# A change to a kernel

A Trainium2 kernel in raw Bass. Each change is traced through the code before it is run; then its result is given, and at the end why.

## The inputs

From the reference program:

~~~python
kernel_name = 'mk_gnn_resnorm_d4_gnn_r32_8e0280'
~~~

The reference program's inputs, by name, type and shape:

~~~text
x: float32 [3125, 256]
src: int32 [53125]
dst: int32 [53125]
edge_attr_128: float32 [53125, 128]
edge_type_16: int32 [53125]
L0_gnn_W1: float32 [256, 128]
L0_gnn_a1: float32 [1, 256]
L0_gnn_W2: float32 [256, 128]
L0_gnn_a2: float32 [1, 256]
L1_gnn_relvectors: float32 [16, 256]
L1_gnn_w_ih: float32 [768, 256]
L1_gnn_w_hh: float32 [768, 256]
L1_gnn_b_ih: float32 [768]
L1_gnn_b_hh: float32 [768]
L2_gnn_W: float32 [256, 256]
L2_gnn_b: float32 [256]
L2_gnn_mag_w: float32 [1, 256]
L2_gnn_mag_b: float32 [1]
L2_gnn_attn_w: float32 [1, 512]
L3_gnn_Wq1: float32 [256, 256]
L3_gnn_bq1: float32 [256]
L3_gnn_Wk1: float32 [256, 256]
L3_gnn_bk1: float32 [256]
L3_gnn_Wv1: float32 [256, 256]
L3_gnn_bv1: float32 [256]
L3_gnn_We1: float32 [128, 256]
L3_gnn_be1: float32 [256]
L3_gnn_Ws1: float32 [256, 256]
L3_gnn_bs1: float32 [256]
L3_gnn_Wq2: float32 [256, 256]
L3_gnn_bq2: float32 [256]
L3_gnn_Wk2: float32 [256, 256]
L3_gnn_bk2: float32 [256]
L3_gnn_Wv2: float32 [256, 256]
L3_gnn_bv2: float32 [256]
L3_gnn_We2: float32 [128, 256]
L3_gnn_be2: float32 [256]
L3_gnn_Ws2: float32 [256, 256]
L3_gnn_bs2: float32 [256]
~~~

## The kernel

This version passes the check below. Parts that the changes do not touch are left out, as marked.

~~~python
from contextlib import ExitStack
import concourse.bass as bass
from concourse import mybir
F32 = mybir.dt.float32
I32 = mybir.dt.int32
BF16 = mybir.dt.bfloat16
ALU = mybir.AluOpType
ACT = mybir.ActivationFunctionType
AX = mybir.AxisListType.X
P = 128
N, F = 3125, 256
E = 53125
NT = -(-N // P)
NP = NT * P
GRP = 5
NG = NT // GRP
# ... lines 17 to 31 left out
NB = 16
# ... lines 33 to 35 left out
LHW = 260
KVW = 256 + LHW
# ... lines 38 to 50 left out
class Chain:
    def __init__(self, eng, sem):
        self.eng, self.sem, self.n = eng, sem, 0
    def __call__(self, ins):
        self.n += 1
        ins.then_inc(self.sem, 1)
        self.eng.wait_ge(self.sem, self.n)
def graph_layers(nc, a, out):
    ctx = ExitStack()
    with ctx:
# ... lines 61 to 67 left out
        def sem(name):
            phase_sems.append(nc.alloc_semaphore(name=name))
            return phase_sems[-1]
# ... lines 71 to 94 left out
        H = room[:, :, 0:F]
# ... lines 96 to 112 left out
        small = sb("small", [P, 3, 16, GRP])
# ... lines 114 to 129 left out
        def group(t, i):
            return t[:, i * GRP:(i + 1) * GRP, :]
# ... lines 132 to 145 left out
        X = held(first_layers, "X", [P, NT, F])
# ... lines 147 to 179 left out
        def start_up():
            ld_x = [sem(f"ld_x{i}") for i in range(NG)]
            names = ("ld_w ld_d ld_s padded consts pads less_ready counted summed row_ready row_spread wprod_ready w_ready packed pk_out starts_ready starts_out starts_in "
                     "tiles_in tables_ready t_ready t_taken lo_ready lo_out u_in u_ready u_out u_back xt_ready xt_taken h_ready h_taken dve pool")
            (ld_w, ld_d, ld_s, padded, consts, pads, less_ready, counted, summed, row_ready, row_spread, wprod_ready, w_ready, packed, pk_out, starts_ready, starts_out, starts_in,
             tiles_in, tables_ready, t_ready, t_taken, lo_ready, lo_out, u_in, u_ready, u_out, u_back, xt_ready, xt_taken, h_ready, h_taken, dv, pl) = [sem("up_" + n) for n in names.split()]
            h_out = [sem(f"up_h_out{u}") for u in range(2)]
            with ExitStack() as scope:
# ... lines 188 to 219 left out
                with nc.Block() as block:
                    @block.sync
                    def _(sp):
# ... lines 223 to 227 left out
                        for i in range(NG):
                            tiles = slice(i * GRP, min(NT - 1, (i + 1) * GRP))
                            sp.dma_start(X[:, tiles, :], a["x"][tiles.start * P:tiles.stop * P, :].rearrange("(t p) f -> p t f", p=P)).then_inc(ld_x[i], 16)
                        sp.dma_start(X[0:TAIL, NT - 1, :], a["x"][(NT - 1) * P:N, :]).then_inc(ld_x[NG - 1], 16)
# ... lines 232 to 277 left out
                    def _(dve):
                        step = Chain(dve, dv)
# ... lines 280 to 282 left out
                        nc.vector.memset(X[:, NT - 1, :], 0.0).then_inc(padded, 1)
# ... lines 284 to 291 left out
                        for q in range(4):
                            for m in range(6):
                                last = nc.vector.tensor_scalar(less[:, q, m, :], blk_b[:, :], float(q * 6 + m + 1), None, ALU.is_lt)
                            last.then_inc(less_ready, 1)
# ... lines 296 to 365 left out
                    def _(pe):
                        def transposes(t):
# ... lines 368 to 371 left out
                            for k in range(2):
                                mm = nc.tensor.transpose(PS[6 + t % 2][:, k * P:(k + 1) * P], X[:, t, k * P:(k + 1) * P], ident[:, :])
# ... lines 374 to 404 left out
                    def _(act):
# ... lines 406 to 414 left out
                        for n in range(2):
                            for lr in range(2):
                                act.wait_ge(wprod_ready, 2 * n + lr + 1)
                                c = F + n + (0 if lr else 2)
                                for half in range(2):
                                    part = wprod[:, 2 * n + lr, half, :]
                                    last = nc.scalar.activation(part, part, ACT.Copy, accum_out=w0[:, half, c:c + 1])
                        last.then_inc(w_ready, 1)
# ... lines 423 to 435 left out
        def moments(dve, step, rows, q):
            stats = small[:, q, 8:14, :].rearrange("p a n -> p (a n)").rearrange("p (n a) -> p n a", n=GRP)
            mv = small[:, q, 14:16, :].rearrange("p a n -> p (a n)").rearrange("p (n a) -> p n a", n=GRP)
            for n in range(GRP):
                last = nc.vector.bn_stats(stats[:, n, :], rows[:, n, :])
            step(last)
            for n in range(GRP):
                last = nc.vector.bn_aggr(mv[:, n, :], stats[:, n, :])
            step(last)
            return nc.vector.tensor_scalar(small[:, q, 1, :], mv[:, :, 1], 1.0e-5, None, ALU.add)
        def normalize(step, out_rows, rows, q):
            mv = small[:, q, 14:16, :].rearrange("p a n -> p (a n)").rearrange("p (n a) -> p n a", n=GRP)
            step(nc.vector.reciprocal(small[:, q, 3, :], small[:, q, 2, :]))
            for n in range(GRP):
                last = nc.vector.tensor_scalar(out_rows[:, n, :], rows[:, n, :], mv[:, n, 0:1], small[:, q, 3, n:n + 1], ALU.subtract, ALU.mult)
            return last
# ... lines 452 to 459 left out
        RA = 32
# ... lines 461 to 465 left out
        def aggregate0():
            names = "lo_in0 lo_in1 lo_in2 lo_in3 oht_ready oh_ready z_terms z_ready w_ready rows_ready products added dve act".split()
            lo_in0, lo_in1, lo_in2, lo_in3, oht_ready, oh_ready, z_terms, z_ready, w_ready, rows_ready, products, added, dv, ac = [
                sem("a0_" + n) for n in names]
            lo_in = (lo_in0, lo_in1, lo_in2, lo_in3)
            oht_out = [sem(f"a0_oht_out{u}") for u in range(3)]
            ends_in, d_in, c_ready, c_out, c_in, f_ready, f_out, f_in = [sem("seg_" + n) for n in "ends_in d_in c_ready c_out c_in f_ready f_out f_in".split()]
# ... lines 473 to 480 left out
            with ExitStack() as scope:
# ... lines 482 to 486 left out
                with nc.Block() as block:
# ... lines 488 to 495 left out
                    def _(sp):
                        def segments(part):
                            if part == 0:
# ... lines 499 to 503 left out
                            elif part == 1:
# ... lines 505 to 507 left out
                            elif part == 2:
# ... lines 509 to 512 left out
                            elif part == 3:
                                sp.wait_ge(f_ready, 1)
                                for n in range(2):
                                    sp.dma_start(f_tab[n, :].rearrange("(b i) -> i b", i=NB), all_c[n * R:n * R + NB, :], allow_slow_non_contiguous=True).then_inc(f_out, 16)
                            elif part == 4:
# ... lines 518 to 531 left out
                    def _(dve):
                        step = Chain(dve, dv)
# ... lines 534 to 569 left out
                        def penalties(b):
# ... lines 571 to 575 left out
                            for n in (b, b + 1):
                                last = nc.vector.tensor_tensor_scan(pen_row[:, n, :], nextB[:, n, :], dB[:, n, :], 0.0, ALU.mult, ALU.max)
                            step(last)
                            nc.vector.tensor_scalar(pen_row[:, some, :], pen_row[:, some, :], BIG, -BIG, ALU.mult, ALU.add)
                        def segments(part):
                            if part == 0:
# ... lines 582 to 588 left out
                            elif part == 1:
# ... lines 590 to 593 left out
                                dve.sem_inc(f_ready, 1)
                            elif part == 2:
                                dve.wait_ge(f_in, 32)
                                step(nc.vector.memset(pen_tile[:, :, :, :, :], -BIG))
                                for n in range(2):
                                    for h in range(H3):
                                        last = nc.vector.tensor_copy(pen_tile[:, n, :, h, 1 - n:NB + 1 - n], c0[:, n, :].rearrange("o (b i) -> o b i", i=NB))
                                step(last)
# ... lines 602 to 607 left out
                        for g in range(NH):
                            blocks = tile_ints(block_i, g * HB, HB, mybir.EngineType.DVE, NT - 1)
                            add_window(4 * g, blocks)
                            if g + 1 < NH:
                                one_hots(g + 1)
                            add_window(4 * g + 1, blocks)
                            if g + 1 < NH:
                                logits(g + 1)
                            if g + 3 < NH:
                                one_hots_of_places(g + 3)
                            add_window(4 * g + 2, blocks)
                            add_window(4 * g + 3, blocks)
                            if 13 <= g < 20:
                                same_node(4 * (g - 13))
                            if 23 <= g < 37:
                                penalties(2 * (g - 23))
# ... lines 624 to 629 stand in the diff
                            s0 = g * HB % RA
                            act.wait_ge(z_ready, g + 1)
                            nc.scalar.activation(grow[:, s0:s0 + HB, F:F + 2], z[:, g % 2, :, :], ACT.Exp, scale=-1.0).then_inc(w_ready, 1)
                            act.wait_ge(w_ready, g + 1)
                            for u in range(HB):
                                for h in range(2):
                                    part = grow[:, s0 + u, h * P:(h + 1) * P]
                                    last = nc.scalar.activation(part, part, ACT.Copy, scale=grow[:, s0 + u, F + h:F + h + 1])
                                last.then_inc(rows_ready, 1)
                    @block.tensor
                    def _(pe):
                        def terms(g):
                            blocks = tile_ints(block_i, g * HB, HB, mybir.EngineType.PE, NT - 1)
                            pe.wait_ge(oht_ready, g + 1)
                            if g >= 2:
                                pe.wait_ge(z_ready, g - 1)
# ... lines 646 to 657 left out
                        def second(r, turn):
                            t, n = 2 * r + 1, window_no(r) + 1
                            pe.wait_ge(rows_ready, t + 1)
                            rows_of, ones_of = grow[:, t % RA, :], oh[:, t // HB % 2, t % HB, :]
                            if last_of_batch(r):
                                pe.wait_ge(added, n - WINS + 1)
                                nc.tensor.matmul(own_window_of(0, r, F + 2), ones_of, rows_of, start=True, stop=True, skip_group_check=True).then_inc(products, 1)
                            else:
                                nc.tensor.matmul(window_by_turn(0, r, turn, F + 2), ones_of, rows_of, start=False, stop=True, skip_group_check=True).then_inc(products, 1)
                        terms(0)
                        terms(1)
                        for r in range(PAIRS):
                            if r % 4 == 0:
                                turn = turns(r, 4)
                            if r % PB == 0:
                                first(r)
                            if not last_of_batch(r):
                                first(r + 1)
                            second(r, turn[r % 4])
                            if r % 4 == 1 and r // 4 + 2 < NH:
# ... lines 678 to 685 stand in the diff
                whh_r = held(scope, "whh_r", [P, 6, F])
                w2_r = held(scope, "w2_r", [P, 2, F])
                atail = held(scope, "atail", [P, 2, ED])
                rows = held(scope, "rows_f0", [P, 3, GRP, F])
                low = held(scope, "low_f0", [P, 2, GRP, F])
                acc_zero, first_spread = sem("f0_acc_zero"), sem("f0_first_spread")
                with nc.Block() as block:
# ... lines 693 to 699 stand in the diff
                        step = Chain(dve, dv)
                        def shares(i):
# ... lines 702 to 707 stand in the diff
                                                         rden.unsqueeze(3).broadcast_to([P, GRP, 2, P]), ALU.mult))
# ... lines 709 to 721 stand in the diff
                                shares(i)
                            if 0 <= i - 1 < NG:
                                sums(i - 1)
                            if i >= 2:
                                norm(i - 2)
                            if i == 1:
                                dve.wait_ge(first_spread, 1)
                                nc.vector.tensor_scalar(not_first[:, :], PS[0][:, 0:NBT], iota_p[:, 0:1], None, ALU.not_equal)
                                dve.wait_ge(u_ready, 4)
                                by_tile = PS[6][:, 0:EU].rearrange("q (j p) -> q j p", j=J)
                                nc.vector.tensor_scalar(in_first[:, :].rearrange("q (p j) -> q j p", j=J), by_tile, iota_p[:, 0:1], None, ALU.is_le)
                                nc.vector.tensor_scalar(in_next[:, :].rearrange("q (p j) -> q j p", j=J), by_tile, iota_p[:, 0:1], None, ALU.is_gt)
                    @block.tensor
                    def _(pe):
                        nc.tensor.matmul(PS[0][:, 0:NBT], ones[0:1, :], first0[:, :], start=True, stop=True).then_inc(first_spread, 1)
                        for n in range(3):
# ... lines 738 to 751 left out
                                        mm = nc.tensor.transpose(PS[4 + n % 2][:, o * P:(o + 1) * P], rows_w[:, half * 3 + o, k * P:(k + 1) * P], ident[:, :])
                                    mm.then_inc(wt_ready, 1)
                                    n += 1
                        for k in range(2):
                            pe.wait_ge(wt_taken, n - 1)
                            for o in range(2):
                                mm = nc.tensor.transpose(PS[4 + n % 2][:, o * P:(o + 1) * P], w2_r[:, o, k * P:(k + 1) * P], ident[:, :])
                            mm.then_inc(wt_ready, 1)
                            n += 1
                    @block.scalar
                    def _(act):
                        def take_weights(n0, n1):
                            for n in range(n0, n1):
                                act.wait_ge(wt_ready, n + 1)
                                if n < 8:
                                    m, k, half = n // 4, n // 2 % 2, n % 2
# ... lines 768 to 781 stand in the diff
                                    nc.scalar.copy(table[:, :].rearrange("q (p j) -> q j p", j=J), PS[n + 1][:, 0:EU].rearrange("q (j p) -> q j p", j=J))
                            if 2 <= i < 5:
                                take_weights((i - 2) * 4, min(10, (i - 1) * 4))
                    @block.sync
                    def _(sp):
                        sp.dma_start(wih_r[:, :, :], a["L1_gnn_w_ih"].rearrange("(o p) k -> p o k", p=P)).then_inc(ld_w, 16)
                        sp.dma_start(whh_r[:, :, :], a["L1_gnn_w_hh"].rearrange("(o p) k -> p o k", p=P)).then_inc(ld_w, 16)
                        sp.dma_start(w2_r[:, :, :], a["L2_gnn_W"].rearrange("(o p) k -> p o k", p=P)).then_inc(ld_w, 16)
                        sp.dma_start(relr[:, :], a["L1_gnn_relvectors"]).then_inc(ld_w, 16)
                        for n in range(2):
                            sp.dma_start(bc_a2[:, n, :], a["L2_gnn_attn_w"][:, n * F:(n + 1) * F].broadcast_to([P, F])).then_inc(ld_x, 16)
                        sp.dma_start(bc_b2[:, 0:F], a["L2_gnn_b"].unsqueeze(0).broadcast_to([P, F])).then_inc(ld_x, 16)
                        sp.dma_start(bc_b2[:, F:F + 1], a["L2_gnn_mag_b"].unsqueeze(0).broadcast_to([P, 1])).then_inc(ld_x, 16)
                        for k in range(2):
                            sp.dma_start(w2T[:, k, F:F + 1], a["L2_gnn_mag_w"][0:1, k * P:(k + 1) * P].rearrange("a p -> p a"),
                                         allow_slow_non_contiguous=True).then_inc(ld_x, 16)
                        sp.dma_start(bc_t[:, :], a["L1_gnn_b_ih"].unsqueeze(0).broadcast_to([P, 768])).then_inc(ld_x, 16)
# ... lines 799 to 804 left out
                        for i in range(NG):
                            sp.wait_ge(x_ready, i + 1)
                            sp.dma_start(table_rows(x_tab, i), group(X, i)).then_inc(x_out, 16)
                        sp.wait_ge(tail_out, 32)
                        sp.wait_ge(ld_x, 16 * 8)
                        sp.wait_ge(x_out, NG * 16)
        def aggregate1():
            a_in = [sem(f"a1_a_in{u}") for u in range(3)]
            aT_out = [sem(f"a1_aT_out{u}") for u in range(3)]
            names = "oh_ready products added at_ready at_taken fix_in fix_out dve".split()
            oh_ready, products, added, at_ready, at_taken, fix_in, fix_out, dv = [sem("a1_" + n) for n in names]
            xt_ready, xt_taken, gh_ready, gh_taken = [sem("a1_" + n) for n in "xt_ready xt_taken gh_ready gh_taken".split()]
            gh_out = [sem(f"a1_gh_out{u}") for u in range(2)]
# ... lines 818 to 822 left out
            with ExitStack() as scope:
# ... lines 824 to 831 left out
                with nc.Block() as block:
# ... lines 833 to 868 left out
                    def _(dve):
# ... lines 870 to 898 left out
                        step = Chain(dve, dv)
# ... lines 900 to 928 left out
                    def _(pe):
# ... lines 930 to 937 left out
                        def hidden_transposes(n):
                            if n >= 1:
                                pe.wait_ge(gh_taken, n)
                            for k in range(2):
                                mm = nc.tensor.transpose(PS[5][:, F + k * P:F + (k + 1) * P], X[:, n, k * P:(k + 1) * P], ident[:, :])
# ... lines 943 to 972 left out
        def finish1():
            names = """c_ready c_taken xt_ready xt_taken mm_ready mm_taken sig_ready tanh_ask tanh_ready var_ready std_ready x_ready z_used t2_ready t2_taken
                       p2_ready p2_taken squared nrm_ready h_ready acc_zero dve act"""
            (c_ready, c_taken, xt_ready, xt_taken, mm_ready, mm_taken, sig_ready, tanh_ask, tanh_ready, var_ready, std_ready, x_ready, z_used, t2_ready, t2_taken,
             p2_ready, p2_taken, squared, nrm_ready, h_ready, acc_zero, dv, ac) = [sem("f1_" + n) for n in names.split()]
            gh_first, gh_rest, gh_n, h_out = [[sem(f"f1_{n}{u}") for u in range(2)] for n in ("gh_first", "gh_rest", "gh_n", "h_out")]
# ... lines 979 to 982 left out
            with ExitStack() as scope:
# ... lines 984 to 993 left out
                with nc.Block() as block:
                    @block.gpsimd
                    def _(pool):
                        for i in range(NG):
                            pool.wait_ge(xt_ready, (i + 1) * GRP)
                            nc.gpsimd.memset(group(acc, i), 0.0).then_inc(acc_zero, 1)
                    @block.sync
                    def _(sp):
# ... lines 1002 to 1008 left out
                        for i in range(NG + 2):
# ... lines 1010 to 1013 left out
                            if j >= 0:
                                sp.wait_ge(h_ready, j + 1)
                                sp.dma_start(table_rows(h2_tab, j)[:, :, 0:F], group(H, j)).then_inc(h_out[j % 2], 16)
# ... lines 1017 to 1020 left out
                    def _(pe):
# ... lines 1022 to 1045 left out
                        def turn(s):
                            if s == 0:
                                pe.wait_ge(c_taken, NC)
                            if s % GRP == 0:
                                pe.wait_ge(x_ready, s // GRP + 1)
                            if s >= 1:
                                pe.wait_ge(t2_taken, s)
                            for k in range(2):
                                mm = nc.tensor.transpose(PS[6][:, k * P:(k + 1) * P], X[:, s, k * P:(k + 1) * P], ident[:, :])
# ... lines 1055 to 1075 left out
                    def _(act):
# ... lines 1077 to 1097 left out
                        def magnitudes(j):
                            act.wait_ge(squared, (j + 1) * GRP)
                            nc.scalar.activation(small[:, j % 3, 5, :], ss[:, j % 2, :, 3], ACT.Sqrt)
                            nc.scalar.activation(small[:, j % 3, 4, :], ss[:, j % 2, :, 0], ACT.Sigmoid).then_inc(nrm_ready, 1)
# ... lines 1102 to 1104 left out
                        for k in range(STEPS1):
# ... lines 1106 to 1121 left out
                            if n == 3 and 0 <= i < NG:
                                act.wait_ge(var_ready, i + 1)
                                nc.scalar.activation(small[:, i % 3, 2, :], small[:, i % 3, 1, :], ACT.Sqrt).then_inc(std_ready, 1)
                    @block.vector
                    def _(dve):
                        step = Chain(dve, dv)
# ... lines 1128 to 1135 left out
                        def begin_gates(i):
                            r, _, n_i, n_h = (gates[:, i % 2, :, q * F:(q + 1) * F] for q in range(4))
                            if i >= 1:
                                dve.wait_ge(x_ready, i)
# ... lines 1140 to 1143 left out
                        def combine(i):
                            u, z = (gates[:, i % 2, :, q * F:(q + 1) * F] for q in range(2))
                            dve.wait_ge(tanh_ready, i + 1)
                            nc.vector.scalar_tensor_tensor(u, z, 1.0, group(X, i), ALU.add, ALU.mult)
# ... lines 1148 to 1150 left out
                            moments(dve, step, nn, i % 3).then_inc(var_ready, 1)
# ... lines 1152 to 1158 left out
                        def scale(j):
# ... lines 1160 to 1163 left out
                            step(nc.vector.tensor_scalar(small[:, q, 5, :], small[:, q, 5, :], 1.0e-12, None, ALU.max))
                            step(nc.vector.reciprocal(small[:, q, 6, :], small[:, q, 5, :]))
                            step(nc.vector.scalar_tensor_tensor(small[:, q, 7, :], small[:, q, 4, :], 1.5, small[:, q, 6, :], ALU.mult, ALU.mult))
                            factor = small[:, q, 7, :]
                            nc.vector.tensor_tensor(s_tab[:, tiles, 0:1], ss[:, j % 2, :, 2:3], factor.unsqueeze(2), ALU.mult)
                            nc.vector.tensor_tensor(lasts[:, j % 2, :, 1:2], ss[:, j % 2, :, 1:2], factor.unsqueeze(2), ALU.mult)
                            for n in range(GRP):
                                last = nc.vector.tensor_scalar(H[:, j * GRP + n, :], H[:, j * GRP + n, :], factor[:, n:n + 1], None, ALU.mult)
                            step(last)
                            dve.sem_inc(h_ready, 1)
                        step(nc.vector.memset(lasts[:, :, :, :], 1.0))
                        for k in range(STEPS1):
# ... lines 1176 to 1184 left out
                            if n == 3 and 0 <= i - 2 < NG:
                                scale(i - 2)
                            if n == 4 and 0 <= i < NG:
                                dve.wait_ge(std_ready, i + 1)
                                normalize(step, group(X, i), nn, i % 3).then_inc(x_ready, 1)
# ... lines 1190 to 1198 left out
        class RunningSoftmax:
            def __init__(self, scope, tag, heads, least):
                self.heads, self.least = heads, least
                names = "x_in tops_ready tops_in carries_ready carries_in fac_ready fac_exp max_ready max_in d_ready w_ready fm_in fm_taken rescaled"
                (self.x_in, self.tops_ready, self.tops_in, self.carries_ready, self.carries_in, self.fac_ready, self.fac_exp, self.max_ready, self.max_in,
                 self.d_ready, self.w_ready, self.fm_in, self.fm_taken, self.rescaled) = [sem(f"{tag}_{n}") for n in names.split()]
# ... lines 1205 to 1226 left out
            def pe(self, pe, b, part, scores_ready, count):
                if part == 0:
# ... lines 1229 to 1234 left out
                elif part == 1:
                    pe.wait_ge(self.tops_ready, b + 1)
                    nc.tensor.transpose(self.cells(self.tops[:, 1:2 * H3 * CELLS + 1])[:, :, 0:NB], self.run[:, P - 1:P], ident[:, :]).then_inc(self.tops_in, 1)
                elif part == 2:
                    pe.wait_ge(self.carries_ready, b + 1)
                    nc.tensor.transpose(self.car, self.into[:, :, :].rearrange("o h i -> o (h i)"), ident[0:1, 0:1]).then_inc(self.carries_in, 1)
                elif part == 3:
                    pe.wait_ge(self.max_ready, b + 1)
                    nc.tensor.transpose(self.max2, self.top[:, :], ident[:, :]).then_inc(self.max_in, 1)
                elif part == 5:
# ... lines 1245 to 1250 left out
            def dve(self, dve, step, b, part):
                heads, R = self.heads, H3 * NB
                if part == 0:
                    dve.wait_ge(self.x_in, b + 1)
                    nc.vector.tensor_tensor_scan(self.run[:, :], pen_next[:, b, :], self.x, -BIG, ALU.add, ALU.max).then_inc(self.tops_ready, 1)
                elif part == 1:
# ... lines 1257 to 1269 left out
                elif part == 2:
# ... lines 1271 to 1274 left out
                elif part == 3:
# ... lines 1276 to 1289 left out
        def aggregate2():
            names = "oht_in0 oht_in1 oht_in2 oh_ready terms_ready sums_done rows_ready products added zeroed dve".split()
            oht_in0, oht_in1, oht_in2, oh_ready, terms_ready, sums_done, rows_ready, products, added, zeroed, dv = [
                sem("a2_" + n) for n in names]
            oht_in = (oht_in0, oht_in1, oht_in2)
            with ExitStack() as scope:
# ... lines 1296 to 1302 left out
                with nc.Block() as block:
# ... lines 1304 to 1317 left out
                    def _(dve):
                        step = Chain(dve, dv)
# ... lines 1320 to 1332 left out
                        def rescale(c, block_of_first):
# ... lines 1334 to 1336 left out
                            part = acc[:, ds(block_of_first, 1), 0:F + 1].rearrange("p a c -> p (a c)")
                            nc.vector.tensor_tensor(part, part, sm.fm[:, :].broadcast_to([P, F + 1]), ALU.mult).then_inc(sm.rescaled, 1)
# ... lines 1339 to 1371 left out
                    def _(act):
                        for b in range(SLOTS):
# ... lines 1374 to 1376 left out
                            for j in range(8):
                                for t in range(c * NB + 2 * j, c * NB + 2 * j + 2):
                                    if 2 * j < weighed(c):
                                        row = grow[:, t % R2, 0:F + 1]
                                        nc.scalar.activation(row, row, ACT.Copy, scale=w[:, c % 2, t % NB:t % NB + 1]).then_inc(rows_ready, 1)
# ... lines 1382 to 1417 left out
        class Projection:
            def __init__(self, scope, layer, rows, onto):
                ln = str(layer)
                self.layer, self.rows, self.onto = ln, rows, onto
                names = "ld_w xt_ready xt_taken mm_ready mm_taken hi_ready mid_ready low_ready rest1_ready rest2_ready".split()
                (self.ld_w, self.xt_ready, self.xt_taken, self.mm_ready, self.mm_taken,
                 self.hi_ready, self.mid_ready, self.low_ready, self.rest1_ready, self.rest2_ready) = [sem(f"p3{ln}_{n}") for n in names]
                self.q = held(scope, f"q{ln}", [P, 2 * GRP, F])
                self.rest = held(scope, f"rest{ln}", [P, 4, F])
                self.out_done = [sem(f"p3{ln}_out{u}") for u in range(2)]
# ... lines 1428 to 1452 left out
            def turn(self, pe, t):
                if t >= 2:
                    pe.wait_ge(self.xt_taken, t - 1)
                for k in range(2):
                    mm = nc.tensor.transpose(PS[6 + t % 2][:, k * P:(k + 1) * P], self.rows[:, t, k * P:(k + 1) * P], ident[:, :])
# ... lines 1458 to 1474 left out
            def round_queries(self, act, t):
# ... lines 1476 to 1481 left out
                if 0 <= t - 2 < NT:
                    act.wait_ge(self.rest2_ready, t - 1)
                    nc.scalar.copy(Q3[:, t - 2, 2, :], self.rest[:, (t - 2) % 4, :]).then_inc(self.low_ready, 1)
            def query_rests(self, pool, t):
                if t < NT:
                    pool.wait_ge(self.hi_ready, t + 1)
                    if t >= 4:
                        pool.wait_ge(self.low_ready, t - 3)
# ... lines 1490 to 1516 left out
        def factors(step, q):
            mv = small[:, q, 14:16, :].rearrange("p a n -> p (a n)").rearrange("p (n a) -> p n a", n=GRP)
            step(nc.vector.reciprocal(small[:, q, 3, :], small[:, q, 2, :]))
            return nc.vector.scalar_tensor_tensor(small[:, q, 0, :], mv[:, :, 0], -1.0, small[:, q, 3, :], ALU.mult, ALU.mult)
        def finish2():
            early.close()
            h_ready, n_ready, t_ask, t_ready, var_ready, std_ready, f_ready, x_ready, x_out, dv, ac = [
                sem("f2_" + n) for n in "h_ready n_ready t_ask t_ready var_ready std_ready f_ready x_ready x_out dve act".split()]
            with ExitStack() as scope:
# ... lines 1526 to 1528 left out
                pr = Projection(scope, 1, X, None)
                acc_zero = sem("f2_acc_zero")
                with nc.Block() as block:
                    @block.gpsimd
                    def _(pool):
                        for i in range(NG):
                            pool.wait_ge(h_ready, i + 1)
                            nc.gpsimd.memset(group(acc, i), 0.0).then_inc(acc_zero, 1)
# ... lines 1537 to 1542 left out
                    def _(dve):
                        step = Chain(dve, dv)
                        def combine(i):
                            q, r = i % 3, hc[:, i % 3, :, :]
                            step(nc.vector.tensor_scalar(small[:, q, 6, :].unsqueeze(2), group(acc, i)[:, :, F:F + 1], 1.0e-10, None, ALU.add))
                            step(nc.vector.reciprocal(small[:, q, 7, :], small[:, q, 6, :]))
                            if i >= 3:
                                dve.wait_ge(x_ready, i - 2)
                            for n in range(GRP):
                                t = i * GRP + n
                                last = nc.vector.scalar_tensor_tensor(r[:, n, :], acc[:, t, 0:F], small[:, q, 7, n:n + 1], H[:, t, :], ALU.mult, ALU.add)
                            last.then_inc(h_ready, 1)
                        def squash(i):
                            q = i % 3
                            dve.wait_ge(n_ready, i + 1)
                            step(nc.vector.tensor_scalar(small[:, q, 5, :], small[:, q, 4, :], 1.0e-15, None, ALU.max))
                            dve.sem_inc(t_ask, 1)
                            step(nc.vector.reciprocal(small[:, q, 6, :], small[:, q, 5, :]))
                            dve.wait_ge(t_ready, i + 1)
                            step(nc.vector.tensor_tensor(small[:, q, 6, :], small[:, q, 6, :], small[:, q, 7, :], ALU.mult))
                            norm, fac = small[:, q, 5, :], small[:, q, 7, :]
                            step(nc.vector.tensor_tensor(norm, small[:, q, 6, :], small[:, q, 4, :], ALU.mult))
                            step(nc.vector.tensor_scalar(fac, norm, 1.0e-8, None, ALU.add))
                            step(nc.vector.reciprocal(small[:, q, 2, :], fac))
                            step(nc.vector.tensor_scalar(fac, small[:, q, 2, :], 0.95, -1.0, ALU.mult, ALU.add))
                            step(nc.vector.tensor_scalar(norm, norm, 0.95, None, ALU.is_gt))
                            step(nc.vector.tensor_tensor(fac, fac, norm, ALU.mult))
                            step(nc.vector.scalar_tensor_tensor(fac, fac, 1.0, small[:, q, 6, :], ALU.add, ALU.mult))
                            r = hc[:, q, :, :]
                            for n in range(GRP):
                                last = nc.vector.scalar_tensor_tensor(r[:, n, :], r[:, n, :], small[:, q, 7, n:n + 1], X[:, i * GRP + n, :], ALU.mult, ALU.add)
                            step(last)
                            moments(dve, step, r, q).then_inc(var_ready, 1)
                        def norm(i):
                            dve.wait_ge(std_ready, i + 1)
                            factors(step, i % 3).then_inc(f_ready, 1)
# ... lines 1579 to 1596 left out
                    def _(act):
# ... lines 1598 to 1601 left out
                        def squares(i):
                            act.wait_ge(h_ready, i + 1)
                            for n in range(GRP):
                                last = nc.scalar.activation(sq[:, n, :], hc[:, i % 3, n, :], ACT.Square, accum_out=ss[:, i % 3, n:n + 1])
                            step(last)
                            nc.scalar.activation(small[:, i % 3, 4, :], ss[:, i % 3, :], ACT.Sqrt).then_inc(n_ready, 1)
                        squares(0)
                        squares(1)
                        for i in range(NG + 2):
                            q = i % 3
                            if i < NG:
                                act.wait_ge(t_ask, i + 1)
                                nc.scalar.activation(small[:, q, 7, :], small[:, q, 5, :], ACT.Tanh).then_inc(t_ready, 1)
                            copies(i - 2, 0, 1)
                            if i < NG:
                                act.wait_ge(var_ready, i + 1)
                                nc.scalar.activation(small[:, q, 2, :], small[:, q, 1, :], ACT.Sqrt).then_inc(std_ready, 1)
                            copies(i - 2, 1, 2)
                            if i < NG:
                                act.wait_ge(f_ready, i + 1)
                                for n in range(GRP):
                                    last = nc.scalar.activation(X[:, i * GRP + n, :], hc[:, q, n, :], ACT.Identity, bias=small[:, q, 0, n:n + 1], scale=small[:, q, 3, n:n + 1])
                                last.then_inc(x_ready, 1)
# ... lines 1625 to 1634 left out
                    def _(pe):
                        def turn(t):
                            if t % GRP == 0:
                                pe.wait_ge(x_ready, t // GRP + 1)
# ... lines 1639 to 1646 left out
                    def _(sp):
                        pr.load(sp)
                        for i in range(NG):
                            sp.wait_ge(x_ready, i + 1)
                            sp.dma_start(table_rows(x_tab, i), group(X, i)).then_inc(x_out, 16)
# ... lines 1652 to 1655 left out
                        sp.wait_ge(x_out, NG * 16)
        UB = 40
# ... lines 1658 to 1660 left out
        OHS = 10
# ... lines 1662 to 1671 left out
        def attend(layer):
            tag = f"t{layer}"
            names = "oht_in0 oht_in1 oht_in2 at_in0 at_in1 at_in2 oh_ready e_ready filled q_ready q_used sums_done msg_ready act_ready products added zeroed k_added v_added dve act".split()
            (oht_in0, oht_in1, oht_in2, at_in0, at_in1, at_in2, oh_ready, e_ready, filled, q_ready, q_used, sums_done, msg_ready, act_ready,
             products, added, zeroed, k_added, v_added, dv, ac) = [sem(f"{tag}_{n}") for n in names]
            oht_in, at_in = (oht_in0, oht_in1, oht_in2), (at_in0, at_in1, at_in2)
            edge_pairs, place = edge_order()
            with ExitStack() as scope:
# ... lines 1680 to 1686 left out
                with nc.Block() as block:
# ... lines 1688 to 1701 left out
                    def _(sp):
                        for g in range(NH):
                            if g >= 3:
                                sp.wait_ge(e_ready, max(place[p] for p in range(4 * (g - 3), 4 * (g - 2))) + 1)
# ... lines 1706 to 1710 left out
                    def _(dve):
                        step = Chain(dve, dv)
                        def add_edge_terms(p):
                            s = 2 * p % UB
                            e = PS[place[p] % 2][:, :].rearrange("p (v f) -> p v f", v=2)
                            dve.wait_ge(e_ready, place[p] + 1)
# ... lines 1717 to 1719 left out
                            part = u_rows[:, s:s + 2, :, 0:C3]
                            nc.vector.tensor_tensor(part, part, e.rearrange("p v (h c) -> p v h c", h=H3), ALU.add).then_inc(v_added, 1)
# ... lines 1722 to 1736 left out
                        def weigh_first_heads(g):
# ... lines 1738 to 1741 left out
                            part, weights = u_rows[:, u:u + HB, 0:heads, 0:C3], u_rows[:, u:u + HB, 0:heads, C3:C3 + 1]
                            nc.vector.tensor_tensor(part, part, weights.broadcast_to([P, HB, heads, C3]), ALU.mult).then_inc(msg_ready, 1)
# ... lines 1744 to 1747 left out
                        def rescale(c, block_of_first):
# ... lines 1749 to 1751 left out
                            part = acc[:, ds(block_of_first, 1), 0:LHW].rearrange("p a (h c) -> p (a h) c", h=H3)
                            nc.vector.tensor_tensor(part, part, sm.fm[:, :].unsqueeze(2).broadcast_to([P, H3, C3 + 1]), ALU.mult).then_inc(sm.rescaled, 1)
# ... lines 1754 to 1799 left out
                    def _(act):
                        def fill(p):
                            u = 2 * p % UB
                            e = PS[place[p] % 2][:, :].rearrange("p (v f) -> p v f", v=2)
                            act.wait_ge(e_ready, place[p] + 1)
# ... lines 1805 to 1809 left out
                        def one_hots(q):
# ... lines 1811 to 1813 left out
                            for v in range(2):
                                last = nc.scalar.activation(pair[:, v, :], iota_n[:, :], ACT.Abs, bias=dlocT[:, 2 * q + v:2 * q + v + 1], scale=-1.0)
                            step(last)
                            nc.scalar.activation(pair, pair, ACT.Relu, bias=ones[:, 0:1], scale=-1.0).then_inc(oh_ready, 1)
                        def weights(b):
                            act.wait_ge(sm.d_ready, b + 1)
                            for i in range(0, tiles_of(b), HB):
                                u = (b * NB + i) % UB
                                last = nc.scalar.activation(u_rows[:, u:u + HB, :, C3:C3 + 1].rearrange("p v h a -> p v (h a)"),
                                                            sm.d[:, :].rearrange("p (h i) -> p i h", h=H3)[:, i:i + HB, :], ACT.Exp)
                            last.then_inc(sm.w_ready, 1)
# ... lines 1825 to 1828 left out
                        for p in range(STEPS):
# ... lines 1830 to 1836 left out
                            if 0 <= q < PAIRS:
# ... lines 1838 to 1840 left out
                                for t in range(2 * q, 2 * q + 2) if q < ACT_PAIRS else ():
                                    for h in range(DVE_HEADS, H3):
                                        part = u_rows[:, t % UB, h, 0:C3]
                                        last = nc.scalar.activation(part, part, ACT.Copy, scale=u_rows[:, t % UB, h, C3:C3 + 1])
                                    last.then_inc(act_ready, 1)
# ... lines 1846 to 1848 left out
                    def _(pe):
                        def edge_terms(p):
# ... lines 1851 to 1853 left out
                            if j >= 2:
                                last = edge_pairs[j - 2]
                                if plain(last):
                                    pe.wait_ge(v_added, plains(last) + 1)
                                else:
                                    pe.wait_ge(filled, last + 1 - plains(last))
# ... lines 1860 to 1862 left out
                            mm.then_inc(e_ready, 1)
# ... lines 1864 to 1890 left out
                        def second(r, turn):
# ... lines 1892 to 1894 left out
                            ones_of, rows_of = oh[:, t % OHS, :], kv[:, t % UB, F:KVW]
                            if last_of_batch(r):
                                pe.wait_ge(added, n - WINS + 1)
                                nc.tensor.matmul(own_window_of(4, r, LHW), ones_of, rows_of, start=True, stop=True, skip_group_check=True).then_inc(products, 1)
                            else:
                                nc.tensor.matmul(window_by_turn(4, r, turn, LHW), ones_of, rows_of, start=False, stop=True, skip_group_check=True).then_inc(products, 1)
# ... lines 1901 to 1925 left out
        def sums_by_head(step, i, q, den, r):
            sums = group(acc, i)[:, :, 0:LHW].rearrange("p n (h c) -> p n h c", h=H3)
            step(nc.vector.tensor_scalar(den[:, q, 0, :, :], sums[:, :, :, C3], 1.0e-16, None, ALU.add))
            step(nc.vector.reciprocal(den[:, q, 1, :, :], den[:, q, 0, :, :]))
            for n in range(GRP):
                last = nc.vector.tensor_tensor(r[:, n, :].rearrange("p (h c) -> p h c", h=H3), sums[:, n, :, 0:C3],
                                               den[:, q, 1, n, :].unsqueeze(2).broadcast_to([P, H3, C3]), ALU.mult)
            step(last)
        def between():
            ld = [sem(f"b_ld{i}") for i in range(NG)]
            ld_x = [sem(f"b_ld_x{u}") for u in range(2)]
            h_ready, dv = [sem("b_" + n) for n in "h_ready dve".split()]
            with ExitStack() as scope:
                skip = held(scope, "skip_b", [P, NT, F])
                rows = held(scope, "rows_b", [P, 2, GRP, F])
# ... lines 1941 to 1943 left out
                acc_zero = sem("b_acc_zero")
                with nc.Block() as block:
                    @block.gpsimd
                    def _(pool):
                        for i in range(NG):
                            pool.wait_ge(h_ready, i + 1)
                            nc.gpsimd.memset(group(acc, i), 0.0).then_inc(acc_zero, 1)
# ... lines 1951 to 1956 left out
                    def _(sp):
                        def rows_of_x(i):
                            sp.dma_start(xr[:, i % 2, :, :], table_rows(x_tab, i)).then_inc(ld_x[i % 2], 16)
                        sp.dma_start(group(skip, 0), table_rows(skip_tab, 0)).then_inc(ld[0], 16)
                        pr.load(sp)
                        for i in range(1, NG):
                            sp.dma_start(group(skip, i), table_rows(skip_tab, i)).then_inc(ld[i], 16)
# ... lines 1964 to 1974 left out
                    def _(dve):
                        step = Chain(dve, dv)
                        def rest(i):
                            q, r = i % 2, rows[:, i % 2, :, :]
                            sums_by_head(step, i, q, den, r)
                            dve.wait_ge(ld[i], 16)
                            step(nc.vector.tensor_tensor(r, r, group(skip, i), ALU.add))
                            nc.vector.tensor_scalar(group(H, i), r, 0.0, None, ALU.max).then_inc(h_ready, 1)
# ... lines 1983 to 2012 left out
        def last_rows():
            ld = [sem(f"l_ld{i}") for i in range(NG)]
            var_ready, std_ready, f_ready, y_ready, y_out, dv = [sem("l_" + n) for n in "var_ready std_ready f_ready y_ready y_out dve".split()]
            with ExitStack() as scope:
                skip = held(scope, "skip_l", [P, NT, F])
                rows = held(scope, "rows_l", [P, 3, GRP, F])
                den = held(scope, "den_l", [P, 2, 2, GRP, H3])
                with nc.Block() as block:
                    @block.sync
                    def _(sp):
                        for i in range(NG):
                            sp.dma_start(group(skip, i), table_rows(skip2_tab, i)).then_inc(ld[i], 16)
                        for i in range(NG - 1):
                            sp.wait_ge(y_ready, (i + 1) * GRP)
                            rows_of = slice(i * GRP * P, (i + 1) * GRP * P)
                            sp.dma_start(out[rows_of, :].rearrange("(t p) f -> p t f", p=P), group(H, i)).then_inc(y_out, 16)
# ... lines 2029 to 2035 left out
                    def _(dve):
                        step = Chain(dve, dv)
                        def rest(i):
                            r = rows[:, i % 3, :, :]
# ... lines 2040 to 2043 left out
                            step(nc.vector.tensor_tensor(r, r, group(skip, i), ALU.add))
                            moments(dve, step, r, i % 3).then_inc(var_ready, 1)
                        for i in range(NG + 1):
                            if i < NG:
                                rest(i)
                            if i >= 1:
                                dve.wait_ge(std_ready, i)
                                factors(step, (i - 1) % 3).then_inc(f_ready, 1)
                    @block.scalar
                    def _(act):
                        for i in range(NG + 1):
                            if i < NG:
                                act.wait_ge(var_ready, i + 1)
                                nc.scalar.activation(small[:, i % 3, 2, :], small[:, i % 3, 1, :], ACT.Sqrt).then_inc(std_ready, 1)
                            if i >= 1:
                                q = (i - 1) % 3
                                act.wait_ge(f_ready, i)
                                for n in range(GRP):
                                    nc.scalar.activation(H[:, (i - 1) * GRP + n, :], rows[:, q, n, :], ACT.Identity, bias=small[:, q, 0, n:n + 1], scale=small[:, q, 3, n:n + 1]
# ... lines 2063 to 2086 left out
~~~

## The check

Each version is built for the chip and then run in the instruction-level simulator with its race detector on. The run must end, and the outputs must be finite and agree with the reference within bounds. A version can fail by a data race, a semaphore race, a deadlock, NaN or inf, wrong values, a read of memory that it has not written, or a refusal by the build. The simulator fills memory that was never written with NaN and refuses most reads of bytes that still belong to an earlier tile.

## Change 1, to the kernel above

~~~diff
--- before.py
+++ after.py
@@ -624,6 +624,9 @@
                             at = {10: 0, 22: 1, 40: 2}.get(g)
                             if at is not None:
                                 segments(at)
+                            if 42 <= g < 52 and g % 2 == 0:
+                                rows_of = group(X, (g - 42) // 2)
+                                nc.vector.tensor_scalar(rows_of, rows_of, -1.0, None, ALU.add)
                     @block.scalar
                     def _(act):
                         for g in range(NH):
@@ -678,8 +681,8 @@
                                 terms(r // 4 + 2)
             gathers_done(ET, RA)
         def finish0():
-            low_ready, e_ready, var_ready, std_ready, x_ready, x_out, dv = [
-                sem("f0_" + n) for n in "low_ready e_ready var_ready std_ready x_ready x_out dve".split()]
+            low_ready, e_ready, onto_x, var_ready, std_ready, f_ready, x_ready, x_out, dv = [
+                sem("f0_" + n) for n in "low_ready e_ready onto_x var_ready std_ready f_ready x_ready x_out dve".split()]
             ld_w, ld_x, wt_ready, wt_taken, u_ready, u_taken, padded, tail_out = [sem("f0w_" + n) for n in "ld_w ld_x wt_ready wt_taken u_ready u_taken padded tail_out".split()]
             with ExitStack() as scope:
                 wih_r = held(scope, "wih_r", [P, 6, F])
@@ -693,7 +696,9 @@
                     @block.gpsimd
                     def _(pool):
                         for i in range(NG):
-                            pool.wait_ge(low_ready, i + 1)
+                            pool.wait_ge(e_ready, i + 1)
+                            part = low[:, i % 2, :, :]
+                            nc.gpsimd.tensor_tensor(part, part, group(X, i), ALU.add).then_inc(onto_x, 1)
                             nc.gpsimd.memset(group(acc, i), 0.0).then_inc(acc_zero, 1)
                     @block.vector
                     def _(dve):
@@ -702,6 +707,8 @@
                             q, r = i % 3, rows[:, i % 3, :, :]
                             den = small[:, q, 4:6, :].rearrange("p h n -> p n h")
                             rden = small[:, q, 6:8, :].rearrange("p h n -> p n h")
+                            if i >= 3:
+                                dve.wait_ge(x_ready, i - 2)
                             step(nc.vector.tensor_scalar(den, group(acc, i)[:, :, F:F + 2], 1.0e-38, None, ALU.max))
                             step(nc.vector.reciprocal(small[:, q, 6:8, :], small[:, q, 4:6, :]))
                             step(nc.vector.tensor_tensor(r.rearrange("p n (h c) -> p n h c", h=2), group(acc, i)[:, :, 0:F].rearrange("p n (h c) -> p n h c", h=2),
@@ -709,13 +716,12 @@
                             nc.vector.tensor_scalar(low[:, i % 2, :, :], r, 0.0, None, ALU.min).then_inc(low_ready, 1)
                         def sums(i):
                             r = rows[:, i % 3, :, :]
-                            dve.wait_ge(e_ready, i + 1)
+                            dve.wait_ge(onto_x, i + 1)
                             step(nc.vector.scalar_tensor_tensor(r, r, 0.0, low[:, i % 2, :, :], ALU.max, ALU.add))
-                            step(nc.vector.scalar_tensor_tensor(r, r, -1.0, group(X, i), ALU.add, ALU.add))
                             moments(dve, step, r, i % 3).then_inc(var_ready, 1)
                         def norm(i):
                             dve.wait_ge(std_ready, i + 1)
-                            normalize(step, group(X, i), rows[:, i % 3, :, :], i % 3).then_inc(x_ready, 1)
+                            factors(step, i % 3).then_inc(f_ready, 1)
                         nc.vector.memset(atail[:, 1, :], 0.0).then_inc(padded, 1)
                         for i in range(NG + 2):
                             if i < NG:
@@ -768,14 +774,20 @@
                                     nc.scalar.copy(wbig[:, m, k, half * 384:(half + 1) * 384], PS[4 + n % 2][:, 0:384]).then_inc(wt_taken, 1)
                                 else:
                                     nc.scalar.copy(w2T[:, n - 8, 0:F], PS[4 + n % 2][:, 0:F]).then_inc(wt_taken, 1)
-                        for i in range(NG + 1):
+                        for i in range(NG + 2):
                             if i < NG:
                                 act.wait_ge(low_ready, i + 1)
                                 nc.scalar.activation(low[:, i % 2, :, :], low[:, i % 2, :, :], ACT.Exp).then_inc(e_ready, 1)
-                            if i >= 1:
+                            if 1 <= i <= NG:
                                 act.wait_ge(var_ready, i)
                                 q = (i - 1) % 3
                                 nc.scalar.activation(small[:, q, 2, :], small[:, q, 1, :], ACT.Sqrt).then_inc(std_ready, 1)
+                            if i >= 2:
+                                act.wait_ge(f_ready, i - 1)
+                                q = (i - 2) % 3
+                                for n in range(GRP):
+                                    last = nc.scalar.activation(X[:, (i - 2) * GRP + n, :], rows[:, q, n, :], ACT.Identity, bias=small[:, q, 0, n:n + 1], scale=small[:, q, 3, n:n + 1])
+                                last.then_inc(x_ready, 1)
                             if i == 1:
                                 for n, table in enumerate((dlocU, srcU, typU)):
                                     act.wait_ge(u_ready, n + 1)
~~~

### Trace

1. The diff, hunk by hunk.
 - aggregate0, DVE: for g = 42, 44, 46, 48, 50, subtract 1 in place from `group(X, 0..4)`; no semaphore.
 - finish0 names: `onto_x` and `f_ready` added.
 - finish0, pool: waits `e_ready` in place of `low_ready`, adds `group(X, i)` into `low[:, i % 2]`, increments `onto_x`, then memsets acc.
 - `shares`: waits `x_ready >= i - 2` for i >= 3.
 - `sums`: waits `onto_x`; the step adding -1 and X is gone. `norm`: `factors` with `f_ready` replaces `normalize` with `x_ready`.
 - ACT: loop of NG + 2 trips; the last part applies Identity from `rows[q]` to X with `small` fields 0 and 3, and increments `x_ready`.

2. Are all five groups reached? NT = ceil(3125/128) = 25, NG = 5. The PE runs `terms(r // 4 + 2)` against NH, four pairs per g, so HB = 8 tiles. 53125 edges need at least 416 tiles, so NH is at least 52. The g values 42 to 50 all occur once, and (g - 42)//2 gives 0, 1, 2, 3, 4. Every X tile loses exactly 1.

3. Does the value stay right? Before: max(r,0) + exp(min(r,0)), then -1 + X. Now low = exp + (X - 1), and `sums` forms max(r,0) + low. It is the same sum in another order, apart from fp32 rounding. Padding rows of tile NT - 1 hold 0 from `memset(X[:, NT - 1, :], 0.0)`, or loaded data, and follow the same algebra.

4. Does something else use X in aggregate0? The printed lines of that phase write and read `grow`, `z`, `oh`, `pen_row` and `pen_tile`, among others, none in X. X comes from `held(first_layers, "X", ...)`, its own allocation. Some sp, pool and scheduling lines are left out, so an unseen reader cannot be excluded. The X loads belong to start_up, an earlier `nc.Block()`.

5. Does the last subtraction (g = 50) precede the pool's read? It has no increment of its own. The pool's first read comes in a later Block after `e_ready >= 1`. That chain runs from DVE's own `shares(0)`: its instructions come after g = 50 on the same DVE queue, and `step` waits sit between. The last of them increments `low_ready`, ACT waits and increments `e_ready`. VectorE is strict FIFO by the Trainium skill's tensor engine page, though its vector page denies that program order alone makes a read-after-write visible. Here `add_window` work for g = 50 and 51 and whole later steps with waits intervene, besides the Block boundary. The internals of that boundary are not printed.

6. Pool operands: `part` is [128, 5, 256] in `low`, and so is `group(X, i)`; all SBUF. GpSimd may not touch PSUM, and nothing here does. An in-place elementwise add keeps each Q7 core on its own 16 partitions. The following memset, on acc, keeps each core on its own 16 partitions too, so no cross-core hazard follows.

7. Low slots. Trip 0: DVE writes low[0], `low_ready` 1, ACT exps in place, `e_ready` 1, pool adds, `onto_x` 1. DVE trip 1: `shares(1)` writes low[1]; `sums(0)` waits `onto_x` 1 and reads low[0] inside `step`. Trip 2: `shares(2)` overwrites low[0] after that step, and both ACT and pool had finished with it before `onto_x` 1. Trip 4 reuses low[0] after `sums(2)` in trip 3. Could the acc memset now overtake `shares(i)`? `e_ready` i + 1 follows `low_ready` i + 1, and the acc reads are before it under `step`. It cannot.

8. X overwrite: the ACT Identity for group i waits `f_ready` i + 1. That follows `std_ready`, `var_ready`, `sums(i)` and `onto_x` i + 1, the pool's only read of that group. The DMA out waits `x_ready`, still incremented once per group, now by ACT on the fifth activation. ScalarE's queue is strict FIFO, so the fifth completes last.

9. Rows slots, now read by ACT late. `shares(3)` writes rows[0] and first waits `x_ready >= 1`, group 0 being done. `shares(4)` writes rows[1] after `x_ready >= 2`. Each wait precedes the writing step, and no further slots are reused.

10. `small` slots. Fields 0 and 3 are written by `factors(step, q)` and read by ACT. norm(3) in trip 5 overwrites slot 0; `shares(4)` had already waited `x_ready >= 2`, which covers group 0. norm(4) overwrites slot 1, group 1, covered by the same value 2. Field 2 for group 3 is rewritten by ACT after `var_ready` 4, from trip 4; its old reader, norm(0) in trip 2, used `step`. Field 1 for group 3 is written in trip 4, after `std_ready` 1. Fields 4 to 7 are DVE only and 8 to 15 are statistics, of which norm(0) reads 14 and 15 before trip 4's moments. `factors` leaves its scale in field 3 under `step`, and its bias instruction carries `f_ready`.

11. Deadlock? `shares(3)` needs `x_ready` 1. ACT trip 2 needs `low_ready` 3 (DVE trip 2), `var_ready` 2 (sums(1), trip 2) and `f_ready` 1 (norm(0), trip 2, needing `std_ready` 1 from ACT trip 1). All precede DVE trip 3. `x_ready` 1 is also issued before `take_weights` in that trip. `shares(4)` needs `x_ready` 2: ACT trip 3 needs `low_ready` 4, `var_ready` 3 and `f_ready` 2, all from DVE trip 3. Last: ACT trip 5 takes `var_ready` 5 and `f_ready` 4 from DVE trip 5; trip 6 takes `f_ready` 5 from norm(4) in DVE trip 6. The table copies at i == 1 keep their waits. No cycle.

12. Semaphores: `onto_x` has one incrementer (pool), `f_ready` one (DVE), `x_ready` one (ACT). No wait can be met by differing writers. Two more names are added; the phase's recycling is left out, but growth is small.

13. Name `factors`: it stands later in the source than finish0, inside the same `graph_layers`. It resolves at call time. No phase call is printed between finish0 and aggregate1, and the calls evidently stand in the omitted tail after `last_rows`.

14. Numbers: Identity computes scale·x + bias with bias = -mean·rstd, one fused rounding, against the earlier subtract then multiply. Cancellation matters only for a mean large against the deviation, which an ELU plus residual does not show. The sign is right: `mv * -1.0 * rstd`.

15. Weighing: no fault follows from the printed lines. The riskiest access is ACT's late read of `rows[:, q]` and `small` fields 0 and 3, closed by `dve.wait_ge(x_ready, i - 2)`. The remainder of doubt is an unseen X user in aggregate0. The forecast is a pass.

Verdict before the run: it passes the check (chance of passing: 88 in 100).

### Result

The version passed the check.

## Why change 1 passed

A near version failed with a data race:

~~~text
RaceCondition: Single-core race (core 0)
WRITE(rows_f0) without proper synchronization with prior op READ(rows_f0) which is Activation instruction #1031, but this WRITE is only synchronized with Activation instructions through #1030.
Prior Instruction I-15593 : ACT Activation wait:S[f0_f_ready]>=1 out=[dt.float32@X_set:[[6400, 128], [1, 256]]] in=[dt.float32@rows_f0_set:[[3840, 128], [1, 256]], dt.float32@small_set:[[240, 128], [1, 1]], dt.float32@small_set+15:[[240, 128], [1, 1]], 0] func=ActivationFunctionType.Identity 
[cut]
~~~

From that version to this one:

~~~diff
--- before.py
+++ after.py
@@ -708,4 +708,6 @@
                             den = small[:, q, 4:6, :].rearrange("p h n -> p n h")
                             rden = small[:, q, 6:8, :].rearrange("p h n -> p n h")
+                            if i >= 3:
+                                dve.wait_ge(x_ready, i - 2)
                             step(nc.vector.tensor_scalar(den, group(acc, i)[:, :, F:F + 2], 1.0e-38, None, ALU.max))
                             step(nc.vector.reciprocal(small[:, q, 6:8, :], small[:, q, 4:6, :]))
@@ -773,15 +775,17 @@
                                 else:
                                     nc.scalar.copy(w2T[:, n - 8, 0:F], PS[4 + n % 2][:, 0:F]).then_inc(wt_taken, 1)
-                        for i in range(NG + 1):
+                        for i in range(NG + 2):
                             if i < NG:
                                 act.wait_ge(low_ready, i + 1)
                                 nc.scalar.activation(low[:, i % 2, :, :], low[:, i % 2, :, :], ACT.Exp).then_inc(e_ready, 1)
-                            if i >= 1:
+                            if 1 <= i <= NG:
                                 act.wait_ge(var_ready, i)
                                 q = (i - 1) % 3
                                 nc.scalar.activation(small[:, q, 2, :], small[:, q, 1, :], ACT.Sqrt).then_inc(std_ready, 1)
-                                act.wait_ge(f_ready, i)
+                            if i >= 2:
+                                act.wait_ge(f_ready, i - 1)
+                                q = (i - 2) % 3
                                 for n in range(GRP):
-                                    last = nc.scalar.activation(X[:, (i - 1) * GRP + n, :], rows[:, q, n, :], ACT.Identity, bias=small[:, q, 0, n:n + 1], scale=small[:, q, 3, n:n + 1])
+                                    last = nc.scalar.activation(X[:, (i - 2) * GRP + n, :], rows[:, q, n, :], ACT.Identity, bias=small[:, q, 0, n:n + 1], scale=small[:, q, 3, n:n + 1])
                                 last.then_inc(x_ready, 1)
                             if i == 1:
~~~

The easiest place to break is the late read of `rows`. Before the change, DVE itself wrote X from `rows`. Now ACT reads `rows[:, q, n, :]` in its Identity, and slot q is used again three groups later: `rows[0]` by groups 0 and 3, `rows[1]` by groups 1 and 4. The line that keeps it right is `dve.wait_ge(x_ready, i - 2)`. `shares(3)` waits for `x_ready` 1 before it writes `rows[0]`, and `shares(4)` waits for 2 before it writes `rows[1]`. The same waits cover ACT's reads of `small` fields 0 and 3, which `factors` rewrites in trips 5 and 6.

The near version lacks that wait. Its message names the read: Activation #1031, waiting for `f0_f_ready` 1, reading `rows_f0` slot 0 and `small` at offsets 0 and 15, into X tile 0. That is group 0's first Identity. The message is cut before it names the writer; likely it is the write of `r` in `shares(3)`. DVE was ordered with ACT only through #1030, likely the Sqrt that raises `std_ready` and that `norm(0)` waits for.

Moving the Identity one trip later does not order it against DVE. No cycle forms either: `x_ready` 1 comes from ACT trip 2, which needs only DVE's trip 2 or earlier, before `shares(3)`. The rule comes from the code and the message.

On a chip. No chip run of this version is shown, and a pass in the simulator leaves that open.

The trace in hindsight. The forecast was right. Step 9 decided it, with steps 10 and 11 for the `small` fields and the cycle.

Step 5 is false in "`add_window` work for g = 50 and 51": all four `add_window` calls of g = 50 stand before the subtraction, so of these two only those of g = 51 follow it. Its conclusion still holds through the later `step` waits and `low_ready`.

Steps 4, 5, 12 and 13 rest in part on left-out lines. The pass settles, for the simulator only, the unseen user of X, the names and the call order. Step 14's claim about the mean is a guess; the pass shows only that the values stay within bounds on the test's inputs.

To carry over. When the last read of a rotating buffer moves from the engine that refills it to another engine, check that the refill waits on the new reader's completion for the slot's previous group, and that this wait needs nothing issued after it.
